# A change to a kernel

A Trainium2 kernel in raw Bass. Each change is traced through the code before it is run; then its result is given, and at the end why.

## The inputs

From the reference program:

~~~python
kernel_name = 'mk_perceiver_d2_seqx_r4_5978d6'
~~~

The reference program's inputs, by name, type and shape:

~~~text
x: float32 [2, 256, 256]
ctx_1024: float32 [2, 4096, 256]
fside_1x1xSxS2_0: float32 [1, 1, 256, 4096]
L0_xattn_Wq: float32 [256, 512]
L0_xattn_Wk: float32 [256, 512]
L0_xattn_Wv: float32 [256, 512]
L0_xattn_Wo: float32 [512, 256]
L0_xattn_bo: float32 [256]
L0_attn_Wq: float32 [256, 256]
L0_attn_Wk: float32 [256, 256]
L0_attn_Wv: float32 [256, 256]
L0_attn_Wb: float32 [256, 4]
L0_attn_Wgamma: float32 [256, 4]
L0_attn_rot_logit: float32 [4]
L0_attn_conv_q: float32 [256, 4]
L0_attn_conv_k: float32 [256, 4]
L0_attn_conv_v: float32 [256, 4]
L0_attn_o_norm_w: float32 [64]
L0_attn_Wo: float32 [256, 256]
L0_attn_frac_conv_w: float32 [4, 256, 2]
L0_attn_frac_gate_w: float32 [256, 1]
L0_attn_frac_gate_b: float32 [1]
L0_attn_mixer_norm_w: float32 [256]
L0_ffn_router_W: float32 [256, 15]
L0_ffn_router_b: float32 [15]
L0_ffn_sW1: float32 [256, 256]
L0_ffn_sb1: float32 [256]
L0_ffn_sW2: float32 [256, 256]
L0_ffn_sb2: float32 [256]
L0_ffn_eW1: float32 [15, 256, 256]
L0_ffn_eb1: float32 [15, 256]
L0_ffn_eW2: float32 [15, 256, 256]
L0_ffn_eb2: float32 [15, 256]
L1_xattn_Wq: float32 [1024, 256]
L1_xattn_Wk: float32 [1024, 256]
L1_xattn_Wv: float32 [1024, 256]
L1_xattn_Wp: float32 [256, 1024]
L1_attn_wq: float32 [256, 256]
L1_attn_bq: float32 [256]
L1_attn_wk: float32 [256, 256]
L1_attn_bk: float32 [256]
L1_attn_wv: float32 [256, 256]
L1_attn_bv: float32 [256]
L1_attn_wo: float32 [256, 256]
L1_attn_bo: float32 [256]
L1_ffn_wf: float32 [256, 256]
L1_ffn_uf: float32 [256, 256]
L1_ffn_bf: float32 [256]
L1_ffn_wi: float32 [256, 256]
L1_ffn_ui: float32 [256, 256]
L1_ffn_bi: float32 [256]
L1_ffn_wc: float32 [256, 256]
L1_ffn_uc: float32 [256, 256]
L1_ffn_bc: float32 [256]
L1_ffn_wo: float32 [256, 256]
L1_ffn_uo: float32 [256, 256]
L1_ffn_bo: float32 [256]
L1_ffn_in_c: float32 [256]
~~~

## The kernel

This version passes the check below. Parts that the changes do not touch are left out, as marked.

~~~python
from contextlib import ExitStack
import numpy as np
import concourse.bass as bass
from concourse import mybir
F32 = mybir.dt.float32
F32R = mybir.dt.float32r
I32 = mybir.dt.int32
ALU = mybir.AluOpType
ACT = mybir.ActivationFunctionType
AX = mybir.AxisListType
P = 128
FREE = 1
B, S, D, S2 = 2, 256, 256, 4096
T = B * S // P
DC = D // P
LN_EPS = 1e-5
class Core:
    def __init__(self, nc, stack):
        self.nc, self.stack = nc, stack
        self.ps = stack.enter_context(nc.psum_tensor("ps", [P, 8, 512], F32))
        self.X = self.sb("X", [P, T, D])
        self.XN = self.sb("XN", [P, T, D])
        self.XNT = self.sb("XNT", [P, DC, T * P])
        self.ident = self.sb("ident", [P, P])
        self.ones = self.sb("ones", [P, P])
# ... lines 26 to 35 left out
        self.CT, self.W, self.BIAS = None, None, None
# ... lines 37 to 39 left out
    def sb(self, name, shape, dtype=F32):
        return self.stack.enter_context(self.nc.sbuf_tensor(name, shape, dtype))
    def sem(self, name):
        return self.stack.enter_context(self.nc.semaphore(name))
def start(nc, c, a):
    cleared = c.sem("ident_cleared")
    with nc.Block() as block:
        @block.sync
        def _(sync):
            load_weights(c, sync, a["wqkv0"], 0)
            load_context(c, sync, a["ctx_t"], 0, range(1))
            sync.dma_start(c.X[:, :, :], a["x"].rearrange("b (u p) d -> p (b u) d", p=P)).then_inc(c.x_in, 16)
            load_context(c, sync, a["ctx_t"], 0, range(1, CONTEXT_CHUNKS))
        @block.vector
        def _(dve):
            dve.memset(c.ones[:, :], 1.0)
# ... lines 56 to 62 left out
def norm_vector_moments(c, dve, k):
    if k == 0:
        dve.wait_ge(c.x_in, 16)
    for t in range(T):
        dve.bn_stats(c.stats[:, t, :], c.X[:, t, :]).then_inc(c.ln_part, 1)
# ... lines 68 to 73 left out
def norm_vector_rows(c, dve, k):
    dve.wait_ge(c.ln_std, k + 1)
    dve.reciprocal(c.inverse[:, :], c.deviation[:, :]).then_inc(c.ln_inv, 1)
    dve.wait_ge(c.ln_inv, k + 1)
    for t in range(T):
        dve.tensor_scalar(c.XN[:, t, :], c.X[:, t, :], c.moments[:, t, 0:1], c.inverse[:, t:t + 1],
                          ALU.subtract, ALU.mult).then_inc(c.ln_rows, 1)
def norm_vector_turned(c, dve, k, bank=0):
    dve.wait_ge(c.ln_turned, k + 1)
    dve.tensor_copy(c.XNT[:, :, :], c.ps[:, bank:bank + DC, :]).then_inc(c.ln_ready, 1)
def norm_tensor(c, pe, k, bank=0):
    for t in range(T):
        pe.wait_ge(c.ln_rows, T * k + t + 1)
        for j in range(DC):
            last = pe.transpose(c.ps[:, bank + j, t * P:(t + 1) * P], c.XN[:, t, j * P:(j + 1) * P], c.ident[:, :])
    last.then_inc(c.ln_turned, 1)
CONTEXT_CHUNKS = 4
def load_weights(c, queue, wqkv, pair):
    queue.dma_start(c.W[:, :, :, :], wqkv[bass.ds(pair, 1), :, :, :, :].rearrange(
# ... lines 93 to 105 left out
def cross_attention(nc, c, k, tag, wqkv, w_out, b_out, ctx_t, biased, heads, scale):
    PAIRS, HD = heads // 2, 64
    START = c.iterations
    END = START + B * PAIRS
    SWITCH = START + PAIRS - 2
    c.iterations, batches_before, loads_before = END, c.batches, c.loads
    c.batches += B
    c.loads += END - START - 1
    stage_loads = 16 * (batches_before // B + 1)
    NG = 8
    KG = S2 // NG
# ... lines 117 to 122 stand in the diff
            return stack.enter_context(nc.sbuf_tensor(f"{tag}_{name}", shape, dtype))
        def sem(name):
            if name not in c.attention:
                c.attention[name] = c.sem(f"cross_{name}")
            return c.attention[name]
        WO = sb("w_out", [P, 2, D])
        QS = sb("queries", [P, S])
        KT = sb("keys", [P, S2])
        VS = sb("values", [P, 2 * NP, P])
        E = sb("scores", [P, NP, HQ, 2, P])
        SUM = sb("sums", [P, HQ, 2, P])
# ... lines 134 to 145 stand in the diff
        piece_done, piece_kept = sem("piece_done"), sem("piece_kept")
        q_done, q_kept = sem("q_done"), sem("q_kept")
        scores_done, scores_kept = sem("scores_done"), sem("scores_kept")
# ... lines 149 to 156 stand in the diff
            return p // PAIRS - START // PAIRS
        def pieces_of(m):
            return V_PIECES if isinstance(m, int) and m == END - 2 else PIECES
        def piece_count(m, piece):
            return NP * m + 24 + pieces_of(m).index(piece) + 1
        def keys_count(p, g):
            if isinstance(p, int) and p == START:
                return NP * START + g + 1
# ... lines 165 to 167 left out
        def loaded(p, sem_of):
            if isinstance(p, int) and p == START:
                return weights_in, stage_loads
            return sem_of, 16 * (p - START + loads_before)
        def scores_bank(kp):
            return c.ps[:, 2 * (kp % 2):2 * (kp % 2) + 2, :].rearrange("p a n -> p (a n)")
        def both(view):
            return view.rearrange("p a b n -> p (a b n)")
        with nc.Block() as block:
            @block.sync
            def _(sync):
                def weights(p, what, sem_of):
                    sync.dma_start(W[:, what, :, :], wqkv[bass.ds((p - START) % PAIRS, 1), :, what, :, :].rearrange(
                        "o p j n -> p (o j) n")).then_inc(sem_of, 16)
                def load(m):
                    if not (isinstance(m, int) and m == START - 1):
                        if not (isinstance(m, int) and m == START):
                            sync.wait_ge(projected, m)
                        sync.dma_start(WO[:, :, :], w_out[bass.ds((m - START) % PAIRS, 1), :, :, :].rearrange(
                            "o p a n -> p (o a) n")).then_inc(w_out_in, 16)
                    if not (isinstance(m, int) and m >= END - 2):
                        sync.wait_ge(q_done, m + 2)
                        weights(m + 2, 0, wq_in)
                        sync.wait_ge(piece_done, keys_count(m + 1, NG - 1))
                        weights(m + 2, 1, wk_in)
                    if not (isinstance(m, int) and (m == START - 1 or m == END - 1)):
                        sync.wait_ge(piece_done, values_count(m, NG - 1))
                        weights(m + 1, 2, wv_in)
                load(START - 1)
                load(START)
                with sync.Fori(START + 1, SWITCH) as m:
# ... lines 199 to 202 left out
                    load_context(c, sync, ctx_t, 1, [j])
                with sync.Fori(SWITCH + 1, END - 2) as m:
                    load(m)
                load(END - 2)
# ... lines 207 to 226 stand in the diff
                    if g == 0:
                        pe.wait_ge(*loaded(p, wk_in))
                    if g % 2 == 0:
                        pe.wait_ge(context_in[g // 2], 16 * (batches_before + row(p)) + 16)
                    for i in range(DC):
                        last = pe.matmul(c.ps[:, bank, :], W[:, 1, i, :], CT[:, i, g * KG:(g + 1) * KG],
                                         start=(i == 0), stop=(i == DC - 1))
                    last.then_inc(piece_done, 1)
                def values(p, g):
                    if g == 0:
                        pe.wait_ge(*loaded(p, wv_in))
                    for n in range(KG // P):
                        for i in range(DC):
                            last = pe.matmul(c.ps[:, PIECE, n * P:(n + 1) * P],
                                             CT[:, i, g * KG + n * P:g * KG + (n + 1) * P], W[:, 2, i, :],
                                             start=(i == 0), stop=(i == DC - 1))
                    last.then_inc(piece_done, 1)
                def piece(m, which):
                    if which not in pieces_of(m):
                        return
                    kind, g = which
                    pe.wait_ge(piece_kept, piece_count(m, which) - 1)
                    if kind == "V":
# ... lines 250 to 259 stand in the diff
                    first = isinstance(p, int) and p == START
                    if kp % 2 == 0:
                        pe.wait_ge(piece_kept, keys_count(p, kp // 2))
                    if kp == 0:
                        pe.wait_ge(q_kept, p + 1)
                        if not first:
# ... lines 266 to 272 stand in the diff
                        at = (2 * kp + n) * P
                        for h in range(2):
                            half = slice(h * HD, (h + 1) * HD)
                            out = c.ps[:, 2 * (kp % 2) + h, :].rearrange("p (t n j) -> p t n j", t=2, n=2)[:, :, n, :]
                            last = pe.matmul(out, KT[half, at:at + P], QS[half, :].rearrange("p (t j) -> p t j", t=2),
                                             start=True, stop=True)
                    last.then_inc(scores_done, 1)
                def weigh(m, g):
                    pe.wait_ge(piece_kept, values_count(m, g))
                    if g == 0 and not (isinstance(m, int) and m == START):
                        pe.wait_ge(o_kept, m)
                    for kp in (2 * g, 2 * g + 1):
                        pe.wait_ge(exp_done, NP * m + kp + 1)
                        for h in range(2):
                            for n in range(2):
                                last = pe.matmul(c.ps[n * HD:(n + 1) * HD, OUT, h * S:(h + 1) * S],
                                                 VS[:, 2 * kp + n, h * HD:(h + 1) * HD], E[:, kp, 2 * h:2 * h + 2, n, :],
                                                 start=(kp == 0 and h == 0), stop=(kp == NP - 1),
# ... lines 291 to 302 stand in the diff
                        last = pe.transpose(c.ps[:, TURNED_PEAKS, n * P:(n + 1) * P], PEAK[:, n, :], c.ident[:, :])
                    last.then_inc(peaks_turned, 1)
                def spread_peaks(p):
                    pe.wait_ge(peaks_placed, p + 1)
                    pe.matmul(c.ps[:, LOWER, :], c.ones[:, :], DIAG[:, :, :].rearrange("p a n -> p (a n)"),
                              start=True, stop=True).then_inc(peaks_spread, 1)
                def project(m):
                    pe.wait_ge(w_out_in, 16 * m + 16)
# ... lines 311 to 319 stand in the diff
                        if attending:
                            weigh(m, g)
                        if scoring:
                            if g in BEFORE_SCORES:
                                piece(m, BEFORE_SCORES[g])
                            scores(m + 1, 2 * g)
                            scores(m + 1, 2 * g + 1)
                            piece(m, AFTER_SCORES[g])
# ... lines 328 to 334 stand in the diff
                        piece(m, ("K", 5))
                        spread_peaks(m + 1)
                    if attending:
                        project(m)
                    if more_keys:
                        piece(m, ("K", 6))
                        queries(m + 2)
                        piece(m, ("K", 7))
                def first_keys(g):
                    if g >= 4:
                        pe.wait_ge(piece_kept, NP * START + g - 3)
                    keys(START, g, PIECE + g % 4)
                def turn_bias(kp):
# ... lines 348 to 351 left out
                    for n in range(2):
                        for qt in range(2):
                            at = (2 * kp + n) * P
                            last = pe.transpose(c.ps[:, kp % 3, (2 * qt + n) * P:(2 * qt + n + 1) * P],
                                                BIAS[:, qt, at:at + P], c.ident[:, :])
                    last.then_inc(bias_turned, 1)
                first_keys(0)
                first_keys(1)
                norm_tensor(c, pe, k, bank=0)
                if b_out is not None:
# ... lines 362 to 368 stand in the diff
                        for kp in range(3 * (g - 2), min(3 * (g - 1), NP)):
                            turn_bias(kp)
                if b_out is not None:
                    pe.wait_ge(b_added, T)
# ... lines 373 to 379 stand in the diff
            @block.scalar
            def _(act):
                def keys_out(count, g, bank):
                    act.wait_ge(piece_done, count)
                    act.activation(KT[:, g * KG:(g + 1) * KG], c.ps[:, bank, :], ACT.Copy).then_inc(piece_kept, 1)
                def piece_out(m, which):
# ... lines 386 to 388 left out
                    count = piece_count(m, which)
                    if kind == "K":
                        keys_out(count, g, PIECE)
                    else:
# ... lines 393 to 410 stand in the diff
                            if g in BEFORE_SCORES:
                                piece_out(m, BEFORE_SCORES[g])
# ... lines 413 to 418 stand in the diff
                            exponential(m, 2 * g + AHEAD + 1)
                    if scoring:
                        piece_out(m, ("V", 6))
# ... lines 422 to 429 stand in the diff
                        exponential(m + 1, 2)
                        exponential(m + 1, 3)
                if b_out is not None:
                    act.dma_start(bo[:, :], b_out.rearrange("(o n) -> o n", o=1)).then_inc(rest_in, 16)
                norm_scalar(c, act, k)
# ... lines 435 to 445 stand in the diff
            @block.vector
            def _(dve):
                def scores_out(p, kp, attending):
                    dve.wait_ge(scores_done, NP * p + kp + 1)
                    if attending:
                        dve.wait_ge(summed, NP * (p - 1) + max(kp, 1))
                    dve.tensor_tensor(E[:, kp, :, :, :].rearrange("p (h t) n j -> p h t (n j)", h=2),
                                      scores_bank(kp).rearrange("p (h t n) -> p h t n", h=2, t=2),
                                      BIAS[:, :, kp * 2 * P:(kp + 1) * 2 * P].unsqueeze(1).to_broadcast([P, 2, 2, 2 * P]),
                                      ALU.add).then_inc(scores_kept, 1)
                def peak(p, kp, n):
                    if n == 0:
                        dve.wait_ge(scores_kept, NP * p + kp + 1)
                    highest = c.ps[:, PEAKS, :].rearrange("p (a j) -> p a j", a=HQ)
                    if kp == 0 and n == 0:
                        ins = dve.tensor_copy(highest, E[:, kp, :, n, :])
                    else:
                        dve.wait_ge(peaked, 2 * NP * p + 2 * kp + n)
                        to = PEAK[:, :, :] if kp == NP - 1 and n == 1 else highest
# ... lines 465 to 478 stand in the diff
                                      AX.X, ALU.max, negate=True).then_inc(peaks_found, 1)
                def place_peaks(p):
                    dve.wait_ge(peaks_found, p + 1)
# ... lines 482 to 495 stand in the diff
                            peak(m + 1, kp - 1, 0)
                        if scoring and biased:
                            scores_out(m + 1, kp, attending)
                            if kp > 0:
                                peak(m + 1, kp - 1, 1)
                        if attending and kp + AHEAD < NP:
                            lower(m, kp + AHEAD)
                        if scoring and not biased and kp > 0:
                            peak(m + 1, kp - 1, 1)
# ... lines 505 to 522 stand in the diff
                if b_out is not None:
                    dve.wait_ge(b_done, 1)
                    for t in range(T):
                        dve.tensor_tensor(c.X[:, t, :], c.X[:, t, :], c.ps[:, 2, 0:D], ALU.add).then_inc(b_added, 1)
                if biased:
                    for kp in range(NP):
                        dve.wait_ge(bias_turned, kp + 1)
                        dve.tensor_copy(BIAS[:, :, kp * 2 * P:(kp + 1) * 2 * P],
                                        c.ps[:, kp % 3, :].rearrange("p (t n) -> p t n", t=2)).then_inc(bias_kept, 1)
                    dve.wait_ge(bias_kept, NP)
                dve.wait_ge(piece_kept, NP * START + NG)
# ... lines 534 to 540 stand in the diff
    def __init__(self, eng, sem):
        self.eng, self.sem, self.n = eng, sem, 0
    def add(self, ins):
        ins.then_inc(self.sem, 1)
        self.n += 1
# ... lines 546 to 550 left out
CH = 32
def chunk_masks():
    r = np.arange(P)
    same = (r[:, None] // CH) == (r[None, :] // CH)
    upper, lower = r[None, :] > r[:, None], r[:, None] > r[None, :]
# ... lines 556 to 558 left out
    masks = [-(same & upper).astype(np.float32), (same & ~lower).astype(np.float32),
# ... lines 560 to 565 left out
def angles():
    inv = (1.0 / 10000.0 ** (np.arange(0, 64, 2, dtype=np.float32) / np.float32(64))).astype(np.float32)
    ang = np.arange(S, dtype=np.float32)[:, None] * inv[None, :]
    both = np.stack([np.sin(ang), np.cos(ang)]).reshape(2, 2, P, 32)
    both = np.broadcast_to(both.transpose(2, 0, 1, 3)[:, :, None, :, None, :], (P, 2, B, 2, 4, 32))
    return np.ascontiguousarray(both.reshape(P, 2, T * 4, 32).astype(np.float32))
def delta_rule(nc, c, k, a):
    H, HD, M = 4, 64, T * 4
    NCH = S // CH
    with ExitStack() as stack:
        def sb(name, shape):
            return stack.enter_context(nc.sbuf_tensor(f"delta_{name}", shape, F32))
        def sem(name):
            return c.sem(f"delta_{name}")
        W = sb("w", [P, 3, DC, D])
        W9 = sb("w9", [P, DC, 9])
        WO = sb("wo", [P, DC, D])
        CW = sb("conv_w", [P, 3, DC, 4])
# ... lines 584 to 592 left out
        Y = sb("convolved", [P, 3, DC, T * P])
# ... lines 594 to 611 left out
        X = sb("inv", [P, M, P])
# ... lines 613 to 619 left out
        OT = sb("o_t", [P, DC, T * P])
# ... lines 621 to 638 left out
        ws_done, ut_done, o_done, o_kept, ku_done, state_done = (
            sem("ws_done"), sem("ut_done"), sem("o_done"), sem("o_kept"), sem("ku_done"), sem("state_done"))
# ... lines 641 to 649 left out
        def gram(kind, t, h):
            at = h // 2 * P
            return c.ps[:, 2 + 2 * kind + h % 2, at:at + P]
# ... lines 653 to 655 left out
        def step_at(n, b, h):
            at = (n % 2) * 2 * B * HD + (2 * b + h // 2) * HD
            return slice(at, at + HD)
        def step_of(bank, row, n, b):
            at = (n % 2) * 2 * B * HD + 2 * b * HD
            return c.ps[row, bank:bank + 2, at:at + 2 * HD].rearrange("p a (u d) -> p u a d", d=HD)
        def by_parity(v):
            return v.rearrange("p (u a) d -> p u a d", a=2)
        with nc.Block() as block:
            @block.sync
            def _(sync):
                for i, (to, what) in enumerate([
                    (W[:, :, :, :], a["delta_w"]), (CW[:, :, :, :], a["delta_conv"]), (W9[:, :, :], a["delta_w9"]),
# ... lines 669 to 678 left out
            def _(pe):
# ... lines 680 to 770 left out
                for n in range(NCH):
                    row = slice(n % 4 * CH, n % 4 * CH + CH)
# ... lines 773 to 787 left out
                    if n >= 2:
                        pe.wait_ge(o_kept, B * (n - 1))
# ... lines 790 to 794 left out
                    for b, h in chains:
                        at = (b * H + h) * HD
# ... lines 797 to 820 left out
            def _(act):
# ... lines 822 to 825 left out
                for s in range(1, 3):
                    act.wait_ge(lin_done, s + 1)
                    for j in range(DC):
                        act.activation(Y[:, s, j, :], c.ps[:, 2 + 2 * s + j, :], ACT.Copy,
                                       scale=CW[:, s, j, 3:4]).then_inc(first_tap, 1)
# ... lines 831 to 835 left out
                for s in range(3):
                    act.wait_ge(convolved, DC * (s + 1))
                    act.activation(Y[:, s, :, :], Y[:, s, :, :], ACT.Silu).then_inc(silu_done, 1)
                act.wait_ge(rows_done, 3)
                act.wait_ge(gates_done, 2)
                for m in range(M):
                    act.activation(U[:, m, :], bank2(6)[:, m * HD:(m + 1) * HD], ACT.Copy,
                                   scale=G9[:, m // H, m % H:m % H + 1]).then_inc(v_ready, 1)
# ... lines 844 to 846 left out
                for s in range(3):
                    act.wait_ge(turned, s + 1)
                    act.activation(CT[:, s, :, :], c.ps[:, 2 + 2 * s:4 + 2 * s, :], ACT.Copy).then_inc(turned_kept, 1)
# ... lines 850 to 854 left out
                act.activation(FRS[:, :, 1], FRS[:, :, 0], ACT.Sqrt, scale=1.0 / D, bias=c.eps[:, 0:1]).then_inc(frac_root, 1)
                act.wait_ge(uw_done, 1)
                act.activation(U[:, :, :].rearrange("p m d -> p (m d)"), bank2(2), ACT.Copy).then_inc(uw_kept, 1)
                act.wait_ge(uw_done, 2)
                act.activation(WT[:, :, :], c.ps[:, 4:6, :], ACT.Copy, scale=-1.0).then_inc(uw_kept, 1)
                for n in range(NCH):
                    row = slice(n % 4 * CH, n % 4 * CH + CH)
                    act.wait_ge(o_done, n + 1)
                    for b in range(B):
                        m = (2 * b + n // 4) * H
                        act.activation(by_parity(O[row, m:m + H, :]), step_of(4, row, n, b), ACT.Copy).then_inc(o_kept, 1)
                act.wait_ge(o_sums, 1)
                act.activation(NS[:, 0, :], NQ[:, 0, :], ACT.Sqrt, scale=1.0 / HD, bias=c.eps[:, 0:1]).then_inc(o_roots, 1)
                act.wait_ge(o_turned, 1)
                act.activation(OT[:, :, :], c.ps[:, 0:DC, :], ACT.Copy).then_inc(o_turned_kept, 1)
# ... lines 870 to 896 left out
            def _(dve):
# ... lines 898 to 978 left out
                for t in range(T):
# ... lines 980 to 984 left out
                    dve.tensor_tensor(by_parity(X[:, mats, :]), src[1], by_parity(mask(2)), ALU.mult).then_inc(grams_kept, 1)
                    dve.wait_ge(grams_kept, 3 * t + 2)
                    dve.tensor_tensor(X[:, mats, :], X[:, mats, :], eye, ALU.add).then_inc(x_kept, 1)
# ... lines 988 to 1018 left out
                for n in range(NCH):
                    row = slice(n % 4 * CH, n % 4 * CH + CH)
                    if n >= 1:
                        dve.wait_ge(ws_done, n)
                        for b in range(B):
                            m = (2 * b + n // 4) * H
                            u = by_parity(U[row, m:m + H, :])
                            dve.tensor_tensor(u, u, step_of(2, row, n, b), ALU.add).then_inc(ut_done, 1)
# ... lines 1027 to 1039 left out
                dve.wait_ge(o_kept, B * NCH)
                st.alone(dve.tensor_tensor(R2[:, :, :], O[:, :, :], O[:, :, :], ALU.mult))
                dve.tensor_reduce(NQ[:, 0, :], R2[:, :, :], AX.X, ALU.add).then_inc(o_sums, 1)
# ... lines 1043 to 1055 left out
def experts(nc, c, k, a):
    N, TOP = 15, 3
    E = N + 1
    with ExitStack() as stack:
        def sb(name, shape, dtype=F32):
            return stack.enter_context(nc.sbuf_tensor(f"moe_{name}", shape, dtype))
        def sem(name):
            return c.sem(f"moe_{name}")
# ... lines 1064 to 1069 left out
        TRI = sb("before", [P, N, N])
# ... lines 1071 to 1076 left out
        CW = sb("weights", [P, T, E])
# ... lines 1078 to 1100 left out
        with nc.Block() as block:
# ... lines 1102 to 1115 left out
            def _(act):
# ... lines 1117 to 1120 left out
                def split_weights(i, layer):
                    raw, parts, _ = WEIGHTS[layer]
                    for s in range(2):
# ... lines 1124 to 1126 left out
                        act.activation(parts[:, s, 0, :, :], raw[:, s, :, :], ACT.Copy).then_inc(w_high, 1)
                split_weights(0, 0)
                act.wait_ge(c.ln_ready, k + 1)
                act.activation(XS[:, 0, :, :], c.XNT[:, :, :], ACT.Copy).then_inc(x_high, 1)
# ... lines 1131 to 1136 left out
                for s in range(2):
# ... lines 1138 to 1141 left out
                    for j in range(DC):
                        act.wait_ge(relu, DC * s + j + 1)
                        act.activation(HS[:, s, 0, j, :], HT[:, s, j, :], ACT.Copy).then_inc(h_high, 1)
                with act.Fori(1, E // 2) as i:
                    split_weights(i, 0)
                    split_weights(i, 1)
                    for s in range(2):
# ... lines 1149 to 1151 left out
                        act.activation(HT[:, s, 0, :], c.ps[:, 2 * s, :], ACT.Relu,
                                       bias=B1[:, bass.ds(i * 2 + s, 1), 0]).then_inc(relu, 1)
                        act.wait_ge(relu, 2 * DC + 2 * i - 2 + s + 1)
                        act.activation(HS[:, s, 0, 0, :], HT[:, s, 0, :], ACT.Copy).then_inc(h_high, 1)
                        act.wait_ge(relu_dve, 2 * i - 2 + s + 1)
                        act.activation(HS[:, s, 0, 1, :], HT[:, s, 1, :], ACT.Copy).then_inc(h_high, 1)
# ... lines 1158 to 1212 left out
            def _(pool):
                pool.memset(CW[:, :, N:E], 1.0).then_inc(cw_ready, 1)
# ... lines 1215 to 1228 left out
            def _(dve):
# ... lines 1230 to 1237 left out
                dve.tensor_reduce(MX[:, :], c.ps[:, 7, 0:T * 16].rearrange("p (t n) -> p t n", n=16)[:, :, 0:N],
                                  AX.X, ALU.max, negate=True).then_inc(maxima, 1)
# ... lines 1240 to 1256 left out
                dve.tensor_copy(CWT[:, :], c.ps[0:E, 0, :]).then_inc(cw_t, 1)
                dve.wait_ge(b2_done, 1)
                for t in range(T):
                    dve.tensor_tensor(c.X[:, t, :], c.X[:, t, :], c.ps[:, 2 + t // 2, t % 2 * D:(t % 2 + 1) * D], ALU.add).then_inc(added, 1)
                def add(i):
                    for s in range(2):
                        dve.wait_ge(y_done[s], i + 1)
                        dve.wait_ge(added, i * (2 * T) + T + s * T)
                        for t in range(T):
                            dve.scalar_tensor_tensor(out=c.X[:, t, :],
                                                     in0=c.ps[:, 4 + 2 * s + t // 2, t % 2 * D:(t % 2 + 1) * D],
                                                     scalar=CW[:, t, bass.ds(i * 2 + s, 1)], in1=c.X[:, t, :],
                                                     op0=ALU.mult, op1=ALU.add).then_inc(added, 1)
# ... lines 1270 to 1282 left out
def quantised_attention(nc, c, k, a):
    HW = 16
    NA = 4 * 2 * HW
    names = ["q", "k", "v", "o"]
    with ExitStack() as stack:
        def sb(name, shape, dt=F32):
            return stack.enter_context(nc.sbuf_tensor(f"quant_{name}", shape, dt))
        def sem(name):
            return c.sem(f"quant_{name}")
        W = sb("w", [P, 4, DC, D])
# ... lines 1293 to 1337 left out
        with nc.Block() as block:
            @block.sync
            def _(sync):
                for i, n in enumerate(names):
                    sync.dma_start(W[:, i, :, :], a[f"L1_attn_w{n}"].rearrange("(j p) n -> p j n", p=P)).then_inc(loads, 16)
# ... lines 1343 to 1348 left out
            def _(act):
                norm_scalar(c, act, k)
                for n in range(4):
                    act.wait_ge(w_turned, n + 1)
                    act.activation(WIT[:, n, :, :].rearrange("p i n -> p (i n)"), psb[:, (2 + n) * 1024:(2 + n) * 1024 + 512],
                                   ACT.Copy).then_inc(w_kept, 1)
                act.wait_ge(v_turned, 1)
                act.activation(VT[:, :, :].rearrange("p t n -> p (t n)"), psb[:, 2 * 1024:3 * 1024], ACT.Copy).then_inc(v_kept, 1)
                act.wait_ge(a_turned, 1)
                act.activation(AIT[:, :, :].rearrange("p j n -> p (j n)"), psb[:, 4 * 1024:5 * 1024], ACT.Copy).then_inc(a_kept, 1)
            @block.tensor
            def _(pe):
                calls = [0]
                def gather(n):
# ... lines 1363 to 1367 left out
                    pe.matmul(c.ps[:, 0, 0:n], c.ones[0:n, 0:P], DG[0:n, 0:n], start=True, stop=True).then_inc(spread, 1)
# ... lines 1369 to 1372 left out
                for n in range(4):
                    pe.wait_ge(w_ready, n + 1)
                    for j in range(DC):
                        for i in range(DC):
                            at = (2 + n) * 1024 + i * D + j * P
# ... lines 1378 to 1389 left out
                for t in range(T):
                    for j in range(DC):
                        at = 2 * 1024 + t * D + j * P
                        last = pe.transpose(psb[:, at:at + P], QI[:, 2, j, t * P:(t + 1) * P], IB[:, :])
                last.then_inc(v_turned, 1)
                for ts in range(4):
                    pe.wait_ge(products, ts + 1)
                    for u in range(2):
                        for j in range(DC):
                            at = (ts * 2 + u) * HW + j * 8
# ... lines 1400 to 1407 left out
                for t in range(T):
                    for j in range(DC):
                        at = 4 * 1024 + j * T * P + t * P
# ... lines 1411 to 1425 left out
            def _(dve):
# ... lines 1427 to 1455 left out
                column(0, c.XNT[:, :, :].rearrange("p j n -> p (j n)")).then_inc(col, 1)
# ... lines 1457 to 1501 left out
                for t in range(2):
                    for s in range(2):
                        dve.tensor_tensor(PRD[:, 2 * t + s, :, :], QI[:, 0, :, t * S:(t + 1) * S],
                                          QI[:, 1, :, s * S:(s + 1) * S], ALU.mult).then_inc(products, 1)
# ... lines 1506 to 1596 left out
def recurrent(nc, c, k, a):
    FG, IG, CG, OG = range(4)
    with ExitStack() as stack:
        def sb(name, shape):
            return stack.enter_context(nc.sbuf_tensor(f"cell_{name}", shape, F32))
        def sem(name):
            return c.sem(f"cell_{name}")
        W = sb("w", [P, 4, DC, D])
# ... lines 1605 to 1609 left out
        H = sb("out", [P, DC, T * P])
        loads, state, sums, gates, kept, new = (sem("loads"), sem("state"), sem("sums"), sem("gates"), sem("kept"),
                                                sem("new"))
        o_sums, o_out, o_turned, added = sem("o_sums"), sem("o_out"), sem("o_turned"), sem("added")
        def bank(gate, j):
            return 2 * gate + 2 + j if gate != OG else j
        with nc.Block() as block:
            @block.sync
            def _(sync):
                sync.dma_start(W[:, :, :, :], a["cell_w"]).then_inc(loads, 16)
# ... lines 1620 to 1622 left out
            def _(pe):
# ... lines 1624 to 1631 left out
                def recur(t):
                    pe.wait_ge(state, t + 1)
                    for gate in (FG, IG, CG):
# ... lines 1635 to 1639 left out
                        last.then_inc(sums, 1)
# ... lines 1641 to 1660 left out
            def _(act):
                norm_scalar(c, act, k)
                act.wait_ge(loads, 16 * 3)
                for t in range(B):
                    for n, gate in enumerate((FG, IG, CG)):
                        act.wait_ge(sums, 3 * t + n + 1)
# ... lines 1667 to 1675 left out
            def _(dve):
# ... lines 1677 to 1680 left out
                dve.tensor_copy(C[:, :, :], BV[:, 4, :].unsqueeze(2).to_broadcast([P, DC, S])).then_inc(state, 1)
# ... lines 1682 to 1689 left out
                for t in range(T):
                    dve.wait_ge(o_turned, t + 1)
                    dve.tensor_tensor(c.X[:, t, :], c.X[:, t, :], c.ps[:, 2 + t, 0:D], ALU.add).then_inc(added, 1)
                dve.wait_ge(added, T)
def finish(nc, c, out):
    stored = c.sem("stored")
    with nc.Block() as block:
        @block.sync
        def _(sync):
            sync.dma_start(out.rearrange("b (u p) d -> p (b u) d", p=P), c.X[:, :, :]).then_inc(stored, 16)
            sync.wait_ge(stored, 16)
def build(nc, a, out, stages=range(6)):
    with ExitStack() as stack:
# ... lines 1703 to 1705 left out
        c.W = first.enter_context(nc.sbuf_tensor("weights", [P, 3, DC, P], F32))
# ... lines 1707 to 1770 left out
~~~

## The check

Each version is built for the chip and then run in the instruction-level simulator with its race detector on. The run must end, and the outputs must be finite and agree with the reference within bounds. A version can fail by a data race, a semaphore race, a deadlock, NaN or inf, wrong values, a read of memory that it has not written, or a refusal by the build. The simulator fills memory that was never written with NaN and refuses most reads of bytes that still belong to an earlier tile. The race detector takes semaphore waits and drains, with what follows from them, as order. Queue order serves between TensorE's matmuls and transposes, except in the row-tile case below; on another engine it does not order a compute instruction's write after an earlier compute instruction's read, whatever the distance. It also counts as data races, when nothing orders them, two engines on one PSUM bank and 32-partition quadrant, reads included; two matmuls from different row tiles of one tiling mode into one bank and quadrant; and two Pool instructions in which different Q7 cores both read or both write the same 16 partitions, the cores being counted from each operand's start partition. A wait on an engine's compute instruction covers its earlier compute instructions. Most reads of SBUF or PSUM bytes last written under another tensor's name are refused, padding included.

## Change 1, to the kernel above

~~~diff
--- before.py
+++ after.py
@@ -117,6 +117,8 @@
     NP = 2 * NG
     HQ = 4
     AHEAD = 4
+    BY_POOL = (5, 7, 9, 11, 13)
+    BY_DVE = [kp for kp in range(NP) if kp not in BY_POOL]
     V_PIECES = [piece for piece in PIECES if piece[0] == "V"]
     with ExitStack() as stack:
         def sb(name, shape, dtype=F32):
@@ -134,12 +136,14 @@
         FOLD = sb("sums_folded", [P, HQ, P])
         PEAK = sb("peaks", [P, HQ, P])
         DIAG = sb("peaks_diagonal", [P, HQ, P])
-        SHARE = sb("shares", [P, HQ * P])
+        LOWERS = sb("lower_by", [P, HQ, P])
+        SHARE = sb("shares", [P, HQ])
         OT = sb("heads_out", [P, HQ * P])
+        Y = sb("projected_shares", [P, 2, 2, D])
         bo = sb("b_out", [1, D])
         CT, W, BIAS = c.CT, c.W, c.BIAS
         PIECE, OUT, PEAKS, LOWER = 4, 5, 6, 7
-        SUMS_SPREAD, TURNED_PEAKS, PROJECTED, QUERIES = 0, 1, 2, 3
+        SUMS, TURNED_PEAKS, QUERIES, PROJECTED, FIRST_QUERIES = 0, 1, 1, 2, 3
         context_in, weights_in = c.context_in, c.weights_in
         wq_in, wk_in, wv_in, w_out_in = sem("wq_in"), sem("wk_in"), sem("wv_in"), sem("w_out_in")
         rest_in = c.sem(f"{tag}_rest_in") if not biased else c.bias_in
@@ -149,8 +153,10 @@
         peaked, peaks_turned, peaks_found = sem("peaked"), sem("peaks_turned"), sem("peaks_found")
         peaks_placed, peaks_spread = sem("peaks_placed"), sem("peaks_spread")
         lowered, exp_done, summed = sem("lowered"), sem("exp_done"), sem("summed")
-        sums_spread, shares_done = sem("sums_spread"), sem("shares_done")
+        sums_turned, shares_done = sem("sums_turned"), sem("shares_done")
+        lower_kept, lowered_too = sem("lower_kept"), sem("lowered_too")
         weighed, o_kept, projected, x_added = sem("weighed"), sem("o_kept"), sem("projected"), sem("x_added")
+        shared = sem("shared")
         b_done, b_added = sem("b_done"), sem("b_added")
         bias_turned, bias_kept = sem("bias_turned"), sem("bias_kept")
         def row(p):
@@ -207,20 +213,54 @@
                 load(END - 1)
             @block.gpsimd
             def _(pool):
-                def sums(m):
-                    for kp in range(1, NP):
-                        pool.wait_ge(exp_done, NP * m + kp + 1)
-                        if kp > 1:
-                            pool.wait_ge(summed, NP * m + kp - 1)
-                        pool.tensor_tensor(both(SUM[:, :, :, :]), both((E[:, 0] if kp == 1 else SUM)[:, :, :, :]),
-                                           both(E[:, kp, :, :, :]), ALU.add).then_inc(summed, 1)
+                def add_up(m, kp):
+                    pool.wait_ge(exp_done, NP * m + kp + 1)
+                    if kp > 1:
+                        pool.wait_ge(summed, NP * m + kp - 1)
+                    pool.tensor_tensor(both(SUM[:, :, :, :]), both((E[:, 0] if kp == 1 else SUM)[:, :, :, :]),
+                                       both(E[:, kp, :, :, :]), ALU.add).then_inc(summed, 1)
+                def fold(m):
                     pool.wait_ge(summed, NP * m + NP - 1)
                     if not (isinstance(m, int) and m == START):
                         pool.wait_ge(shares_done, m)
                     pool.tensor_tensor(FOLD[:, :, :], SUM[:, :, 0, :], SUM[:, :, 1, :], ALU.add).then_inc(summed, 1)
-                sums(START)
-                with pool.Fori(START + 1, END) as m:
-                    sums(m)
+                def lower(m, kp):
+                    pool.wait_ge(lower_kept, m + 1)
+                    pool.wait_ge(scores_kept, NP * m + kp + 1)
+                    at = E[:, kp, :, :, :]
+                    pool.tensor_tensor(at, at, LOWERS[:, :, :].unsqueeze(2).to_broadcast([P, HQ, 2, P]),
+                                       ALU.add).then_inc(lowered_too, 1)
+                def add(m, b):
+                    tokens = c.X[:, 2 * b:2 * b + 2, :]
+                    for h in range(2):
+                        pool.wait_ge(shared, 4 * m + 2 * h + 2)
+                        if h == 1:
+                            pool.wait_ge(x_added, 2 * m + 1)
+                        pool.tensor_tensor(tokens, Y[:, h, :, :], tokens, ALU.add).then_inc(x_added, 1)
+                def sweep(m, b, attending, scoring):
+                    for g in range(NG):
+                        if attending and 2 * g + AHEAD + 3 in BY_POOL:
+                            lower(m, 2 * g + AHEAD + 3)
+                        if attending and 2 * g + AHEAD < NP:
+                            add_up(m, 2 * g + AHEAD)
+                            add_up(m, 2 * g + AHEAD + 1)
+                    if attending:
+                        fold(m)
+                        add(m, b)
+                    if scoring:
+                        add_up(m + 1, 1)
+                        lower(m + 1, AHEAD + 1)
+                        add_up(m + 1, 2)
+                        add_up(m + 1, 3)
+                if b_out is not None:
+                    pool.wait_ge(b_added, T)
+                sweep(START - 1, 0, False, True)
+                sweep(START, 0, True, True)
+                with pool.Fori(START + 1, START + PAIRS) as m:
+                    sweep(m, 0, True, True)
+                with pool.Fori(START + PAIRS, END - 1) as m:
+                    sweep(m, 1, True, True)
+                sweep(END - 1, 1, True, False)
             @block.tensor
             def _(pe):
                 def keys(p, g, bank):
@@ -250,10 +290,10 @@
                         values(m + 1, g)
                     else:
                         keys(m + 2, g, PIECE)
-                def queries(p):
+                def queries(p, bank=QUERIES):
                     pe.wait_ge(*loaded(p, wq_in))
                     for i in range(DC):
-                        last = pe.matmul(c.ps[:, QUERIES, 0:S], W[:, 0, i, :], c.XNT[:, i, bass.ds(row(p) * S, S)],
+                        last = pe.matmul(c.ps[:, bank, 0:S], W[:, 0, i, :], c.XNT[:, i, bass.ds(row(p) * S, S)],
                                          start=(i == 0), stop=(i == DC - 1))
                     last.then_inc(q_done, 1)
                 def scores(p, kp):
@@ -266,7 +306,7 @@
                             pe.wait_ge(peaks_found, p)
                     if kp == 0 and not first and not (isinstance(p, int) and p == START + 1):
                         pe.wait_ge(shares_done, p - 1)
-                        pe.wait_ge(x_added, p - 1)
+                        pe.wait_ge(shared, 4 * (p - 1))
                     if kp >= 2:
                         pe.wait_ge(scores_kept, NP * p + kp - 1)
                     for n in range(2):
@@ -291,12 +331,13 @@
                                                  skip_group_check=True)
                     if g == NG - 1:
                         last.then_inc(weighed, 1)
-                def spread_sums(m, scoring):
+                def turn_sums(m, scoring):
                     pe.wait_ge(summed, NP * m + NP)
                     if scoring:
                         pe.wait_ge(scores_kept, NP * (m + 1) + NP - 1)
-                    pe.matmul(c.ps[:, SUMS_SPREAD, :], c.ones[:, :], FOLD[:, :, :].rearrange("p a n -> p (a n)"),
-                              start=True, stop=True).then_inc(sums_spread, 1)
+                    for n in range(HQ):
+                        last = pe.matmul(c.ps[:, SUMS, n:n + 1], FOLD[:, n, :], c.ones[:, 0:1], start=True, stop=True)
+                    last.then_inc(sums_turned, 1)
                 def turn_peaks(p):
                     pe.wait_ge(peaked, 2 * NP * p + 2 * NP)
                     for n in range(HQ):
@@ -311,9 +352,9 @@
                     pe.wait_ge(o_kept, m + 1)
                     for qt in range(2):
                         for h in range(2):
-                            last = pe.matmul(c.ps[:, PROJECTED, qt * D:(qt + 1) * D],
+                            last = pe.matmul(c.ps[:, PROJECTED + h, qt * D:(qt + 1) * D],
                                              OT[:, h * S + qt * P:h * S + (qt + 1) * P], WO[:, h, :],
-                                             start=(h == 0), stop=(h == 1))
+                                             start=True, stop=True)
                     last.then_inc(projected, 1)
                 def sweep(m, attending, scoring, more_keys):
                     for g in range(NG):
@@ -328,7 +369,7 @@
                     if scoring:
                         piece(m, ("V", 6))
                     if attending:
-                        spread_sums(m, scoring)
+                        turn_sums(m, scoring)
                     if scoring:
                         piece(m, ("V", 7))
                         turn_peaks(m + 1)
@@ -362,7 +403,7 @@
                     pe.wait_ge(rest_in, 16)
                     pe.matmul(c.ps[:, 2, 0:D], c.ones[0:1, 0:P], bo[0:1, :], start=True, stop=True).then_inc(b_done, 1)
                 pe.wait_ge(c.ln_ready, k + 1)
-                queries(START)
+                queries(START, FIRST_QUERIES)
                 for g in range(2, NG):
                     first_keys(g)
                     if biased:
@@ -373,7 +414,8 @@
                 if biased:
                     pe.wait_ge(bias_kept, NP)
                 sweep(START - 1, False, True, True)
-                with pe.Fori(START, END - 2) as m:
+                sweep(START, True, True, True)
+                with pe.Fori(START + 1, END - 2) as m:
                     sweep(m, True, True, True)
                 sweep(END - 2, True, True, False)
                 sweep(END - 1, True, False, False)
@@ -393,18 +435,33 @@
                         act.wait_ge(piece_done, count)
                         act.activation(VS[:, 4 * g:4 * g + 4, :].rearrange("p a n -> p (a n)"), c.ps[:, PIECE, :],
                                        ACT.Copy).then_inc(piece_kept, 1)
-                def queries_out(p):
+                def queries_out(p, bank=QUERIES):
                     act.wait_ge(q_done, p + 1)
-                    act.activation(QS[:, :], c.ps[:, QUERIES, 0:S], ACT.Copy, scale=scale).then_inc(q_kept, 1)
+                    act.activation(QS[:, :], c.ps[:, bank, 0:S], ACT.Copy, scale=scale).then_inc(q_kept, 1)
                 def scores_out(p, kp, attending):
                     act.wait_ge(scores_done, NP * p + kp + 1)
                     if attending:
                         act.wait_ge(summed, NP * (p - 1) + max(kp, 1))
                     act.activation(both(E[:, kp, :, :, :]), scores_bank(kp), ACT.Copy).then_inc(scores_kept, 1)
                 def exponential(p, kp):
-                    act.wait_ge(lowered, NP * p + kp + 1)
+                    if kp in BY_POOL:
+                        act.wait_ge(lowered_too, len(BY_POOL) * p + BY_POOL.index(kp) + 1)
+                    else:
+                        act.wait_ge(lowered, len(BY_DVE) * p + BY_DVE.index(kp) + 1)
                     at = both(E[:, kp, :, :, :])
                     act.activation(at, at, ACT.Exp).then_inc(exp_done, 1)
+                def output(m):
+                    act.wait_ge(weighed, m + 1)
+                    act.activation(OT[:, :], c.ps[:, OUT, :], ACT.Copy).then_inc(o_kept, 1)
+                def take_shares(m):
+                    act.wait_ge(shares_done, m + 1)
+                    act.wait_ge(projected, m + 1)
+                    if not (isinstance(m, int) and m == START):
+                        act.wait_ge(x_added, 2 * m)
+                    for h in range(2):
+                        for qt in range(2):
+                            act.activation(Y[:, h, qt, :], c.ps[:, PROJECTED + h, qt * D:(qt + 1) * D], ACT.Copy,
+                                           scale=SHARE[:, 2 * h + qt:2 * h + qt + 1]).then_inc(shared, 1)
                 def sweep(m, attending, scoring, more_keys):
                     for g in range(NG):
                         if scoring:
@@ -413,6 +470,8 @@
                             if not biased:
                                 scores_out(m + 1, 2 * g, attending)
                                 scores_out(m + 1, 2 * g + 1, attending)
+                            if g == NG - 1 and attending:
+                                output(m)
                             piece_out(m, AFTER_SCORES[g])
                         if attending and 2 * g + AHEAD < NP:
                             exponential(m, 2 * g + AHEAD)
@@ -422,8 +481,13 @@
                         piece_out(m, ("V", 7))
                         piece_out(m, ("K", 5))
                         exponential(m + 1, 0)
+                        exponential(m + 1, 1)
+                    elif attending:
+                        output(m)
+                    if attending:
+                        take_shares(m)
+                    if scoring:
                         piece_out(m, ("K", 6))
-                        exponential(m + 1, 1)
                         if more_keys:
                             queries_out(m + 2)
                         piece_out(m, ("K", 7))
@@ -435,11 +499,12 @@
                 act.wait_ge(c.ln_std, k + 1)
                 keys_out(NP * START + 1, 0, PIECE)
                 keys_out(NP * START + 2, 1, PIECE + 1)
-                queries_out(START)
+                queries_out(START, FIRST_QUERIES)
                 for g in range(2, NG):
                     keys_out(NP * START + g + 1, g, PIECE + g % 4)
                 sweep(START - 1, False, True, True)
-                with act.Fori(START, END - 2) as m:
+                sweep(START, True, True, True)
+                with act.Fori(START + 1, END - 2) as m:
                     sweep(m, True, True, True)
                 sweep(END - 2, True, True, False)
                 sweep(END - 1, True, False, False)
@@ -465,14 +530,18 @@
                         ins = dve.tensor_tensor(to, highest, E[:, kp, :, n, :], ALU.max)
                     ins.then_inc(peaked, 1)
                 def lower(p, kp):
+                    if kp in BY_POOL:
+                        return
                     if kp == 0:
                         dve.wait_ge(peaks_spread, p + 1)
                     at = E[:, kp, :, :, :]
                     dve.tensor_tensor(at, at, c.ps[:, LOWER, :].rearrange("p (a j) -> p a j", a=HQ).unsqueeze(2)
                                       .to_broadcast([P, HQ, 2, P]), ALU.add).then_inc(lowered, 1)
                 def shares(m):
-                    dve.wait_ge(sums_spread, m + 1)
-                    dve.reciprocal(SHARE[:, :], c.ps[:, SUMS_SPREAD, :]).then_inc(shares_done, 1)
+                    dve.wait_ge(sums_turned, m + 1)
+                    if not (isinstance(m, int) and m == START):
+                        dve.wait_ge(shared, 4 * m)
+                    dve.reciprocal(SHARE[:, :], c.ps[:, SUMS, 0:HQ]).then_inc(shares_done, 1)
                 def find_peaks(p):
                     dve.wait_ge(peaks_turned, p + 1)
                     dve.tensor_reduce(c.ps[:, LOWER, 0:HQ], c.ps[:, TURNED_PEAKS, :].rearrange("p (a j) -> p a j", a=HQ),
@@ -482,14 +551,6 @@
                     dve.tensor_tensor(DIAG[:, :, :], c.ident[:, :].unsqueeze(1).to_broadcast([P, HQ, P]),
                                       c.ps[:, LOWER, 0:HQ].unsqueeze(2).to_broadcast([P, HQ, P]),
                                       ALU.mult).then_inc(peaks_placed, 1)
-                def output(m):
-                    dve.wait_ge(weighed, m + 1)
-                    dve.wait_ge(shares_done, m + 1)
-                    dve.tensor_tensor(OT[:, :], c.ps[:, OUT, :], SHARE[:, :], ALU.mult).then_inc(o_kept, 1)
-                def add(m):
-                    dve.wait_ge(projected, m + 1)
-                    tokens = c.X[:, bass.ds(row(m) * 2, 2), :].rearrange("p t n -> p (t n)")
-                    dve.tensor_tensor(tokens, c.ps[:, PROJECTED, :], tokens, ALU.add).then_inc(x_added, 1)
                 def sweep(m, attending, scoring):
                     for kp in range(NP):
                         if scoring and kp > 0:
@@ -505,18 +566,17 @@
                     if scoring:
                         peak(m + 1, NP - 1, 0)
                         peak(m + 1, NP - 1, 1)
-                    if attending:
-                        shares(m)
                     if scoring:
                         find_peaks(m + 1)
                         place_peaks(m + 1)
                     if attending:
-                        output(m)
+                        shares(m)
                     if scoring:
                         for kp in range(AHEAD):
                             lower(m + 1, kp)
-                    if attending:
-                        add(m)
+                            if kp == 1:
+                                dve.tensor_copy(LOWERS[:, :, :].rearrange("p a j -> p (a j)"),
+                                                c.ps[:, LOWER, :]).then_inc(lower_kept, 1)
                 norm_vector_moments(c, dve, k)
                 norm_vector_rows(c, dve, k)
                 norm_vector_turned(c, dve, k, bank=0)
@@ -534,7 +594,8 @@
                 if b_out is not None:
                     dve.wait_ge(b_added, T)
                 sweep(START - 1, False, True)
-                with dve.Fori(START, END - 1) as m:
+                sweep(START, True, True)
+                with dve.Fori(START + 1, END - 1) as m:
                     sweep(m, True, True)
                 sweep(END - 1, True, False)
 class Steps:
~~~

### Trace

1. Diff in order.
 - Constants: `BY_POOL = (5, 7, 9, 11, 13)`, with `BY_DVE` the other eleven.
 - Buffers: new `LOWERS` [P,4,128] and `Y` [P,2,2,256]; `SHARE` shrinks to [P,4]. Banks: SUMS 0, TURNED_PEAKS 1, QUERIES 1, PROJECTED 2 and 3, FIRST_QUERIES 3.
 - Semaphores: `sums_turned`, `lower_kept`, `lowered_too`, `shared`.
 - Pool: `add_up`, `fold`, `lower`, `add`, new sweep and loops.
 - TensorE: `queries` takes a bank; `scores` waits on `shared`; `turn_sums`; `project` into two banks; START trip unrolled.
 - ScalarE: `exponential` waits on two semaphores; `output`, `take_shares`.
 - VectorE: skips BY_POOL, copies `LOWERS`, takes a smaller reciprocal; `shares` moves after `place_peaks`; `output` and `add` go.

2. Counts of the split lowering. Pool issues `lower(m + 1, AHEAD + 1)`, which is kp 5, in sweep m. In the next sweep g=0,1,2,3 give 7,9,11,13 and g=4 gives 15, not in the tuple. Five per p, in index order, match `len(BY_POOL) * p + index + 1`. VectorE lowers 0..3 at the tail and 4,6,8,10,12,14,15 in the sweep: eleven, in `BY_DVE` order. Each semaphore has one incrementing engine. START accumulates through `c.iterations`, so a second call starts at the right base.

3. Does Pool read `LOWERS` before it is written, or does VectorE overwrite it too early? `lower` waits `lower_kept >= m + 1`, and the copy increments once per p. The overwrite for m+1 follows `lower(m + 1, 0)`, which waits `peaks_spread`. That comes from `peaked` for all of m+1, hence from every `scores_kept`. `scores_out(m+1, 13)` waits `summed` 16m+13, which is `add_up(m, 13)`, behind `lower(m, 13)` on Pool. A wait on an engine's compute instruction covers its earlier compute instructions, so the overwrite is ordered.

4. The E slots. Pool's in-place add waits `scores_kept` for the write. VectorE's peak reads of the same slot lie before `peaks_turned`, hence before the copy that raises `lower_kept`. Exp waits on the proper semaphore. Refill by `scores_out` waits `summed`, and `weigh(m, g)` precedes the matching scores on TensorE. Closed by those waits.

5. SUM and FOLD on Pool. `fold(m)` reads SUM, and `add_up(m + 1, 1)` later overwrites it on the same engine, where queue order does not suffice. `add_up` waits on exp(m+1,1), which waits on VectorE's `lower(m+1,1)`, issued after `shares(m)`, which waits `sums_turned`, which waits `summed` 16m+16, the fold itself. Closed. FOLD's rewrite waits `shares_done >= m`, so `turn_sums(m-1)` has read it.

6. Bank 0. `turn_sums(m)` waits `scores_kept` 16(m+1)+15, so score block 14 has been taken out. Four single-matmul groups write columns 0..3; each `start=True` clears bits and not data, as the Trainium skill's PSUM page states, and nothing accumulates. VectorE reads columns 0:4. The next writer is `scores(m+2, 0)`, waiting `shares_done` m+1. At END-1 there are no new scores; `turn_sums(END-1)` follows fold(END-1), which waited for `shares(END-2)`. At m=START the scores of START+1 skip the wait, and no shares of this call precede them.

7. Bank 1. `queries(m+2)` writes it after `spread_peaks(m+1)`, which waits `peaks_placed`, behind `find_peaks`. ScalarE's read raises `q_kept`, on which `scores(m+2, 0)` waits. The first queries use bank 3, outside the norm's 0 and 1, bias row's 2, bias turns' 0..2 and first keys' 4..7.

8. Banks 2 and 3. Block 15 lies there, while `turn_sums` waits only through block 14. Can `project(m)` meet a reader of block 15? `turn_peaks(m+1)`, earlier on TensorE, waits for all peaks, which need `scores_kept` of 15. Next: `scores(p, 1)` must follow `take_shares(p-2)`; at kp 0 TensorE waits `shared >= 4*(p-1)`. With END-1 no scores intervene, yet `project(END-1)` waits `o_kept` END from `output(END-1)`, queued behind `take_shares(END-2)` on ScalarE. Ordered.

9. Banks 5 and 7. `weigh` at g=0 waits `o_kept >= m`, now ScalarE's read. `output(m)` overwrites OT only after `weighed`, raised by TensorE after `project(m-1)`. In the sweeps, bank 7 readers, the copy included, are VectorE instructions; `find_peaks` waits through `peaked` from a later VectorE instruction, so its write follows them.

10. SHARE, Y and X. `shares(m)` waits `shared >= 4*m` before overwriting SHARE; `take_shares` waits `shares_done` and `projected`. Y's overwrite waits `x_added >= 2*m`, both adds of m-1. Pool's h=0 waits `shared` 4m+2, h=1 waits 4m+4 and `x_added` 2m+1. Does trip m+1's h=0 follow trip m's h=1 on X? Its `shared` wait comes from `take_shares(m+1)`, which waited `x_added` 2m+2. Yes. The bias adds are covered by `b_added`; without bias, VectorE's norm reads precede `shares(START)`.

11. Values. The E index is (h t), n, j, so FOLD slice n times ones gives query-by-partition sums in column 2h+t, just `SHARE[:, 2 * h + qt:...]`. Scaling a head's projection by its token's reciprocal equals scaling before projecting, since each head has its own bank. Pool's b is 0 for START..START+PAIRS-1 and 1 after, matching `row`.

12. Deadlock, middle trip. ScalarE g=2 takes scores 4 and 5, needing add_ups 4 and 5, whose exps were issued at g=0. At g=7 `output(m)` needs `weigh(m, 7)`, which TensorE issues before scores 14. Tail: TensorE runs V6, turn_sums, V7, turn_peaks, K5, spread, project, K6; ScalarE runs V6, V7, K5, exps 0 and 1, take_shares, K6. VectorE places peaks, then `shares(m)`, then the lowers. Fold precedes Pool's `add(m)`, so `turn_sums` does not wait on `take_shares(m)`. No cycle. At END-1 `output` precedes `take_shares` by the `elif`.

13. Legality and space. Pool touches only SBUF, all from partition 0, so Q7 core splits agree. The scale is a [P,1] SBUF operand. Printed large buffers (E 64, CT and BIAS 32 each, KT and VS 16 each) and the rest sum near 198 KiB against about 208; the small left-out ones cannot be added.

14. The last X write now lies on Pool at the block's end. The next stage's `bn_stats` with k > 0 has no visible wait on it. Formerly VectorE wrote last, likewise without a printed wait. What the block's exit orders is not shown, so this stays a residual risk.

15. No fault is found in the printed lines. The riskiest new access is Pool's read of `LOWERS` against VectorE's overwrite, closed by `act.wait_ge(summed, NP * (p - 1) + max(kp, 1))` or its VectorE twin. The forecast is a pass, with step 14 and space as the remaining doubts.

Verdict before the run: it passes the check (chance of passing: 80 in 100).

### Result

The version passed the check.

## Why change 1 passed

A near version failed with a data race:

~~~text
PsumBankConflict: PSUM bank conflict (core 0): Activation READ(ps) and the earlier PE WRITE(ps) both use PSUM bank 1, partitions 0-31, and nothing orders them: the earlier instruction is PE instruction #3018 and engine Activation is only synchronized with PE instructions through #3008.
Prior Instruction I-5220 :  PE Matmult out=[dt.float32@ps_set+896:[[4096, 128], [1, 128]]] in=[dt.float32@ident_set:[[128, 128], [1, 128]], dt.float32@bias_set+4480:[[8192, 128], [1, 128]]] start_tensor_calc=True stop_tensor_calc=True is_transpose=True tile_size=(128, 128) tile_position=(0, 0)  update:S[cross_bias_turned]++1
[cut]
~~~

From that version to this one (the hunks that bear on the fault; 4 others are left out):

~~~diff
--- before.py
+++ after.py
@@ -144,5 +144,5 @@
         CT, W, BIAS = c.CT, c.W, c.BIAS
         PIECE, OUT, PEAKS, LOWER = 4, 5, 6, 7
-        SUMS, TURNED_PEAKS, QUERIES, PROJECTED = 0, 1, 1, 2
+        SUMS, TURNED_PEAKS, QUERIES, PROJECTED, FIRST_QUERIES = 0, 1, 1, 2, 3
         context_in, weights_in = c.context_in, c.weights_in
         wq_in, wk_in, wv_in, w_out_in = sem("wq_in"), sem("wk_in"), sem("wv_in"), sem("w_out_in")
@@ -289,8 +291,8 @@
                     else:
                         keys(m + 2, g, PIECE)
-                def queries(p):
+                def queries(p, bank=QUERIES):
                     pe.wait_ge(*loaded(p, wq_in))
                     for i in range(DC):
-                        last = pe.matmul(c.ps[:, QUERIES, 0:S], W[:, 0, i, :], c.XNT[:, i, bass.ds(row(p) * S, S)],
+                        last = pe.matmul(c.ps[:, bank, 0:S], W[:, 0, i, :], c.XNT[:, i, bass.ds(row(p) * S, S)],
                                          start=(i == 0), stop=(i == DC - 1))
                     last.then_inc(q_done, 1)
@@ -402,5 +404,5 @@
                     pe.matmul(c.ps[:, 2, 0:D], c.ones[0:1, 0:P], bo[0:1, :], start=True, stop=True).then_inc(b_done, 1)
                 pe.wait_ge(c.ln_ready, k + 1)
-                queries(START)
+                queries(START, FIRST_QUERIES)
                 for g in range(2, NG):
                     first_keys(g)
@@ -434,7 +436,7 @@
                         act.activation(VS[:, 4 * g:4 * g + 4, :].rearrange("p a n -> p (a n)"), c.ps[:, PIECE, :],
                                        ACT.Copy).then_inc(piece_kept, 1)
-                def queries_out(p):
+                def queries_out(p, bank=QUERIES):
                     act.wait_ge(q_done, p + 1)
-                    act.activation(QS[:, :], c.ps[:, QUERIES, 0:S], ACT.Copy, scale=scale).then_inc(q_kept, 1)
+                    act.activation(QS[:, :], c.ps[:, bank, 0:S], ACT.Copy, scale=scale).then_inc(q_kept, 1)
                 def scores_out(p, kp, attending):
                     act.wait_ge(scores_done, NP * p + kp + 1)
@@ -498,5 +500,5 @@
                 keys_out(NP * START + 1, 0, PIECE)
                 keys_out(NP * START + 2, 1, PIECE + 1)
-                queries_out(START)
+                queries_out(START, FIRST_QUERIES)
                 for g in range(2, NG):
                     keys_out(NP * START + g + 1, g, PIECE + g % 4)
~~~

The easiest place to break was the bank of the first queries. `QUERIES` moves from 3 to 1, but before the first sweep TensorE goes from the first queries to `first_keys(2)` and the `turn_bias` transposes, which write `c.ps[:, kp % 3, ...]`, banks 0 to 2. The change keeps those queries in bank 3 through `queries(START, FIRST_QUERIES)` and `queries_out(START, FIRST_QUERIES)`.

The near version used `queries(START)` and `queries_out(START)`, both in bank 1. Its message names an Activation read against a PE transpose in bank 1. `ps_set+896` is bank 1, column 384, and `bias_set+4480` gives `qt` 1, `kp` 1, `n` 1: `turn_bias(1)`. The Activation read is likely `queries_out(START)`, since the read's instruction is cut.

Bank 3 is free of the norm (0, 1), the output bias (2) and the first keys (4 to 7). Its next printed writer is `scores(START, 1)`, behind `pe.wait_ge(q_kept, p + 1)`. The kernel before the change had bank 3 from `QUERIES` itself.

In later trips `queries(m + 2)` may use bank 1: `spread_peaks(m + 1)` has waited `peaks_placed`, behind `find_peaks`, and `q_kept` guards the next scores.

The rule is the checker's bank-and-quadrant rule, met in the message; the Trainium skill's PSUM page calls the same overlap a real collision.

The trace in hindsight. The forecast was right. Step 7 decided it: "The first queries use bank 3, outside the norm's 0 and 1, bias row's 2, bias turns' 0..2 and first keys' 4..7". It left out bank 3's next writer, which `q_kept` orders. Step 15 ranked `LOWERS` as riskier; the near run shows the bank choice was the closer call.



Step 13's sizes for `CT` and `BIAS` rest on left-out lines; its printed total recounts to 198 KiB with them, and the pass settles that the kernel fits. Step 14's doubt about the next stage's read of `c.X` rested on unseen block-exit behaviour; the pass settles it for the checker only. Behaviour on the chip was not run.

To carry over. When a steady-state PSUM buffer is moved to another bank, check its first use separately against the prologue's writers of that bank, such as bias transposes, and follow the new bank to its next writer and the wait in front of it.
